# Serialising the GPSIMD set-up fills in a hand-synchronised PNA layer kernel

A Trainium2 kernel in raw Bass, reviewed for correctness before it was run.

## The reference

~~~python
import numpy as np
import jax
import jax.numpy as jnp
def _softmax(x, axis=-1):
    return jax.nn.softmax(x, axis=axis)
def _gelu(x):
    return jax.nn.gelu(x, approximate=True)
def _silu(x):
    return jax.nn.silu(x)
def _sigmoid(x):
    return jax.nn.sigmoid(x)
def _layernorm(x, axis=-1, eps=1e-05):
    m = jnp.mean(x, axis=axis, keepdims=True)
    v = jnp.var(x, axis=axis, keepdims=True)
    return (x - m) / jnp.sqrt(v + eps)
def _scatter_add(tgt, idx, src, axis=0):
    return tgt.at[idx].add(src)
def _segment_sum(src, seg, n):
    return jax.ops.segment_sum(src, seg, n)
kernel_name = 'mk_adj_resnorm_d1_adj_r2_c1aaba'
def setup_inputs(seed: int=0):
    np.random.seed(seed)
    _w = jnp.asarray
    def _rec_inputs():
        import jax
        import jax.numpy as jnp
        _gk = jax.random.key(seed)
        x = -0.003407 + 1.001 * jax.random.normal(jax.random.fold_in(_gk, 1), (32, 256, 64), jnp.float32)
        _a = jax.random.bernoulli(jax.random.fold_in(_gk, 2), 0.0625, (32, 256, 256))
        _a = jnp.logical_or(_a, jnp.swapaxes(_a, -1, -2))
        _a = jnp.logical_or(_a, jnp.eye(256, dtype=bool))
        _af = _a.astype(jnp.float32)
        adj = _af
        return (x, adj)
    x, adj = _rec_inputs()
    def _L0_gnn_setup():
        import jax, jax.numpy as jnp
        import numpy as np
        B, N, DIN, DOUT = (8, 128, 64, 64)
        AVG_D_LOG = 4.86
        EPS = 1e-05
        NEG_BIG = 1000000000.0
        N_AGG, N_SCALE = (4, 3)
        def _pna_forward(x, adj, W_pre, b_pre, W_post, b_post):
            n = adj.shape[1]
            h_i = jnp.broadcast_to(x[:, :, None, :], (x.shape[0], n, n, x.shape[-1]))
            h_j = jnp.broadcast_to(x[:, None, :, :], (x.shape[0], n, n, x.shape[-1]))
            h_cat = jnp.concatenate([h_i, h_j], axis=-1)
            h_mod = jnp.einsum('bnme,ed->bnmd', h_cat, W_pre) + b_pre
            deg = adj.sum(-1)
            deg_safe = jnp.maximum(deg, 1.0)[..., None]
            mask = (adj > 0)[..., None]
            s1 = jnp.einsum('bnm,bnmd->bnd', adj, h_mod)
            mean = s1 / deg_safe
            s2 = jnp.einsum('bnm,bnmd->bnd', adj, h_mod * h_mod)
            var = jax.nn.relu(s2 / deg_safe - mean * mean)
            std = jnp.sqrt(var + EPS)
            mx = jnp.max(jnp.where(mask, h_mod, -NEG_BIG), axis=2)
            mn = jnp.min(jnp.where(mask, h_mod, NEG_BIG), axis=2)
            m = jnp.concatenate([mean, mx, mn, std], axis=-1)
            log_deg = jnp.log(deg + 1.0)[..., None]
            amp = m * (log_deg / AVG_D_LOG)
            att = m * (AVG_D_LOG / jnp.maximum(log_deg, EPS))
            m_all = jnp.concatenate([m, amp, att], axis=-1)
            m_cat = jnp.concatenate([x, m_all], axis=-1)
            return jnp.einsum('bne,ed->bnd', m_cat, W_post) + b_post
        key = jax.random.key(seed)
        k1, k2, k3, k4, k5, k6 = jax.random.split(key, 6)
        inp = jax.random.normal(k1, (B, N, DIN), dtype=jnp.float32)
        adj = jax.random.randint(k2, (B, N, N), 0, 2).astype(jnp.float32)
        W_pre = jax.random.normal(k3, (2 * DIN, DIN), dtype=jnp.float32) / np.sqrt(2 * DIN)
        b_pre = jnp.zeros((DIN,), dtype=jnp.float32)
        post_in = (N_AGG * N_SCALE + 1) * DIN
        W_post = jax.random.normal(k4, (post_in, DOUT), dtype=jnp.float32) / np.sqrt(post_in)
        b_post = jnp.zeros((DOUT,), dtype=jnp.float32)
        return {'input': inp, 'adj': adj, 'W_pre': W_pre, 'b_pre': b_pre, 'W_post': W_post, 'b_post': b_post}
    _L0_gnn_all = _L0_gnn_setup()
    _L0_gnn_in = {k: v for k, v in _L0_gnn_all.items() if k in ('W_pre', 'b_pre', 'W_post', 'b_post')}
    del _L0_gnn_all
    return {'x': x, 'adj': adj, 'L0_gnn_W_pre': _L0_gnn_in['W_pre'], 'L0_gnn_b_pre': _L0_gnn_in['b_pre'], 'L0_gnn_W_post': _L0_gnn_in['W_post'], 'L0_gnn_b_post': _L0_gnn_in['b_post']}
def reference(x, adj, L0_gnn_W_pre, L0_gnn_b_pre, L0_gnn_W_post, L0_gnn_b_post):
    import jax
    import jax.numpy as jnp
    def _L0_gnn_ref(input, adj, W_pre, b_pre, W_post, b_post):
        import jax, jax.numpy as jnp
        import numpy as np
        B, N, DIN, DOUT = (8, 128, 64, 64)
        AVG_D_LOG = 4.86
        EPS = 1e-05
        NEG_BIG = 1000000000.0
        N_AGG, N_SCALE = (4, 3)
        def _pna_forward(x, adj, W_pre, b_pre, W_post, b_post):
            n = adj.shape[1]
            h_i = jnp.broadcast_to(x[:, :, None, :], (x.shape[0], n, n, x.shape[-1]))
            h_j = jnp.broadcast_to(x[:, None, :, :], (x.shape[0], n, n, x.shape[-1]))
            h_cat = jnp.concatenate([h_i, h_j], axis=-1)
            h_mod = jnp.einsum('bnme,ed->bnmd', h_cat, W_pre) + b_pre
            deg = adj.sum(-1)
            deg_safe = jnp.maximum(deg, 1.0)[..., None]
            mask = (adj > 0)[..., None]
            s1 = jnp.einsum('bnm,bnmd->bnd', adj, h_mod)
            mean = s1 / deg_safe
            s2 = jnp.einsum('bnm,bnmd->bnd', adj, h_mod * h_mod)
            var = jax.nn.relu(s2 / deg_safe - mean * mean)
            std = jnp.sqrt(var + EPS)
            mx = jnp.max(jnp.where(mask, h_mod, -NEG_BIG), axis=2)
            mn = jnp.min(jnp.where(mask, h_mod, NEG_BIG), axis=2)
            m = jnp.concatenate([mean, mx, mn, std], axis=-1)
            log_deg = jnp.log(deg + 1.0)[..., None]
            amp = m * (log_deg / AVG_D_LOG)
            att = m * (AVG_D_LOG / jnp.maximum(log_deg, EPS))
            m_all = jnp.concatenate([m, amp, att], axis=-1)
            m_cat = jnp.concatenate([x, m_all], axis=-1)
            return jnp.einsum('bne,ed->bnd', m_cat, W_post) + b_post
        return _pna_forward(input, adj, W_pre, b_pre, W_post, b_post)
    x = _layernorm(x + _L0_gnn_ref(x, adj, L0_gnn_W_pre, L0_gnn_b_pre, L0_gnn_W_post, L0_gnn_b_post), axis=-1)
    return x
_drawn_inputs = setup_inputs
def setup_inputs(seed=0):
    import zlib
    import numpy as np
    out = dict(_drawn_inputs(seed))
    spreads = {'L0_gnn_b_pre': (0.0, 0.1), 'L0_gnn_b_post': (0.0, 0.1)}
    factors = {}
    for name, (base, spread) in spreads.items():
        noise = np.random.default_rng([zlib.crc32(name.encode()), seed]).standard_normal(out[name].shape)
        drawn = base * np.exp(spread * noise) if base else spread * noise
        out[name] = jnp.asarray(drawn.astype(out[name].dtype))
    for name, factor in factors.items():
        out[name] = (out[name] * factor).astype(out[name].dtype)
    return out
~~~

## The kernel before

This version failed with a data race:

~~~text
RaceCondition: Serialization hazard (Pool instruction with Q7 core 0 writing SBUF partitions 64-79 then Pool instruction with Q7 core 4 writing SBUF partitions 64-79): the earlier instruction is Pool instruction #5 and engine Pool is only synchronized with Pool instructions through #4 when the current instruction issues; two Q7 cores both reading, or both writing, the same 16 SBUF partitions at the same time can corrupt data and hang the Pool engine (seen on trn2 hardware). Make the Pool engine wait for the earlier instruction's completion before it issues the current one.
Earlier instruction:
I-3168 :  PL Memset out=[dt.float32@w_pq_set+8256:[[128, 1], [1, 64]]] mode=Const constant=0  update:S[fills_done]++1
Current instruction:
I-3169 :  PL Memset out=[dt.float32@table0_set:[[1664, 128], [32, 52]]] mode=Const constant=3463342888  update:S[fills_done]++1
~~~

~~~python
from contextlib import ExitStack
import numpy as np
import concourse.bass as bass
from concourse import mybir
F32 = mybir.dt.float32
BF16 = mybir.dt.bfloat16
ALU = mybir.AluOpType
ACT = mybir.ActivationFunctionType
AX = mybir.AxisListType
P = 128
B, N, D = 32, 256, 64
H = N // P
K = 5
S = 2 ** K
TILES = P // S
GH = -(-P // K)
G = H * GH
R = G // TILES
PAD = GH * K
FILLS = -(-R // 2)
TFILLS = -(-R // 4)
J = 3
AVG_D_LOG = 4.86
EPS = 1e-05
EMPTY = -1e9
CH = 4
CHUNKS = B // CH
STATS = 9
STORE_LAG = 6
DEG_SMALL = 4
LOOP_FIRST, UNROLL = 4, 4
LOOP_TRIPS = (B - LOOP_FIRST) // UNROLL
def constants():
    sign = np.zeros((P, H, R // H + 1, P), np.int8)
    for g in range(G):
        k, r, j = g // GH, g // TILES, g % TILES
        for i in range(K):
            m = K * (g % GH) + i
            if m < P:
                for s in range(S):
                    sign[m, k, r - (R // H) * k, S * j + s] = 1 if s >> i & 1 else -1
    bias = np.array([[1.0 - bin(s % S).count("1")] for s in range(P)], np.float32)
    return np.eye(P, dtype=np.float32), sign.reshape(P, -1), bias
def pna_layer(nc, x, adj, w_pre, b_pre, w_post, b_post, ident_in, sign_in, bias_in, out):
    with ExitStack() as ctx:
        def sb(name, shape, dt=F32):
            return ctx.enter_context(nc.sbuf_tensor(name, shape, dt))
        def sem(name):
            return ctx.enter_context(nc.semaphore(name))
        ident = sb("ident", [P, P])
        sign_i = sb("sign_i", [P, H, R // H + 1, P], mybir.dt.int8)
        sign = sb("sign", [P, H, R // H + 1, P], BF16)
        hot_bias = sb("hot_bias", [P, 1])
        w_pq = sb("w_pq", [D + 1, 2 * D])
        w_qq = sb("w_qq", [D, 2 * D])
        w_pT = sb("w_pT", [D, D + 1])
        w_fold = sb("w_fold", [D, 2, J, D])
        w_sum = sb("w_sum", [D, J, D])
        w_x = sb("w_x", [D + 1, J, D])
        w_x0 = sb("w_x0", [D + 1, D])
        w_ms = sb("w_ms", [P, J, D])
        w_mx = sb("w_mx", [P, J, D])
        w_mean = sb("w_mean", [P, 3, J])
        adj_all = sb("adj_all", [P, 2, CH, H, N])
        deg = sb("deg", [P, B * H])
        deg1 = sb("deg1", [P, B * H])
        deg_safe = sb("deg_safe", [P, B * H])
        deg_inv = sb("deg_inv", [P, B * H])
        deg_part = sb("deg_part", [P, B * H])
        scaler = sb("scaler", [P, B * H, 2])
        x_in = [sb(f"x_in{i}", [P, H, D]) for i in range(2)]
        adj_in = [sb(f"adj_in{i}", [P, H, N]) for i in range(2)]
        adjT = [sb(f"adjT{i}", [P, H, N]) for i in range(2)]
        mask = [sb(f"mask{i}", [P, H, N], BF16) for i in range(2)]
        xT = [sb(f"xT{i}", [D + 1, H, PAD]) for i in range(4)]
        pq = [sb(f"pq{i}", [P, H, 3, D]) for i in range(2)]
        table = [sb(f"table{i}", [P, G, S]) for i in range(2)]
        tableT = [sb(f"tableT{i}", [P, R, P]) for i in range(2)]
        hot = [sb(f"hot{i}", [P, R, N]) for i in range(2)]
        acc = [sb(f"acc{i}", [P, TILES, N]) for i in range(2)]
        folded = sb("folded", [P, 2, N])
        best = [sb(f"best{i}", [P, N]) for i in range(2)]
        uv = [sb(f"uv{i}", [P, H, 2, D]) for i in range(2)]
        pool_a = sb("pool_a", [P, H, D])
        pool_b = sb("pool_b", [P, H, D])
        pool_c = sb("pool_c", [P, H, D])
        var = [sb(f"var{i}", [P, H, D]) for i in range(2)]
        ms = [sb(f"ms{i}", [P, H, 2, D]) for i in range(2)]
        msT = [sb(f"msT{i}", [P, H, P]) for i in range(2)]
        z = [sb(f"z{i}", [P, H, J, D]) for i in range(2)]
        zs = sb("zs", [P, H, 2, D])
        y1 = sb("y1", [P, H, D])
        y = [sb(f"y_out{i}", [P, H, D]) for i in range(2)]
        y_sq = sb("y_sq", [P, H, D])
        sumsq = sb("sumsq", [P, 2, H])
        root = sb("root", [P, 2, H])
        rstd = sb("rstd", [P, 2, H])
        result = [sb(f"result{i}", [P, H, D]) for i in range(2)]
        eps_col = sb("eps_col", [P, 1])
        ps_main = ctx.enter_context(nc.psum_tensor("ps_main", [P, TILES, 2, N], F32))
        ps_hot = [ctx.enter_context(nc.psum_tensor(f"ps_hot{i}", [P, 2, N], F32)) for i in range(2)]
        ps_a = ctx.enter_context(nc.psum_tensor("ps_a", [P, 4 * P], F32))
        ps_b = ctx.enter_context(nc.psum_tensor("ps_b", [P, 4 * P], F32))
        s_const = sem("const_loaded")
        s_x = [sem(f"x_loaded{i}") for i in range(2)]
        s_adj = [sem(f"adj_loaded{i}") for i in range(2)]
        s_all = [sem(f"adj_chunk_loaded{i}") for i in range(2)]
        s_out = [sem(f"stored{i}") for i in range(2)]
        s_fill = sem("fills_done")
        s_setup = sem("setup_step")
        s_setup_pe = sem("setup_pe")
        s_signs = sem("signs_ready")
        s_deg = sem("deg_step")
        s_log = sem("log_ready")
        s_adjT_ps = sem("adjT_in_psum")
        s_xT_ps = sem("xT_in_psum")
        s_q_ps = sem("q_in_psum")
        s_pq_ps = sem("pq_in_psum")
        s_tabT_ps = sem("tableT_in_psum")
        s_hot_ps = sem("hot_in_psum")
        s_sum_ps = sem("sums_in_psum")
        s_msT_ps = sem("msT_in_psum")
        s_z_ps = sem("z_in_psum")
        s_round = sem("round_in_psum")
        s_adjT = sem("adjT_ready")
        s_xT = sem("xT_ready")
        s_p = sem("p_ready")
        s_pq = sem("pq_ready")
        s_tabT = sem("tableT_ready")
        s_hot = sem("hot_ready")
        s_uv = sem("uv_ready")
        s_std = sem("std_ready")
        s_msT = sem("msT_ready")
        s_acc0 = sem("acc_started")
        s_z = sem("z_copied")
        s_sq = sem("sumsq_ready")
        s_root = sem("root_ready")
        s_tab = sem("table_step")
        s_acc = sem("acc_step")
        s_fold = sem("fold_step")
        s_rstd = sem("rstd_ready")
        s_go_x = sem("go_x_transposes")
        s_go_mask = sem("go_mask")
        s_go_var = sem("go_var")
        s_mask = sem("mask_ready")
        s_stat = sem("stats_step")
        s_y = sem("y_step")
        s_res = sem("result_ready")
        def wait(eng, s, value):
            if not isinstance(value, int) or value > 0:
                eng.wait_ge(s, value)
        def half(b, c):
            return 8 * b + (16 - 8 * (c % 2))
        def at(s, n):
            return isinstance(s, int) and s == n
        def steps(eng, one_step):
            def has(s):
                return "".join(n for i, n in enumerate("PQMZ") if 0 <= s - i < B)
            for s in range(LOOP_FIRST):
                one_step(s, s % 4, has(s))
            with eng.Fori(0, LOOP_TRIPS) as i:
                for u in range(UNROLL):
                    one_step(UNROLL * i + (LOOP_FIRST + u), u, "PQMZ")
            for s in range(B, B + 3):
                one_step(s, s % 4, has(s))
        x_rows = x.rearrange("b (p t) d -> b p t d", t=H)
        adj_rows = adj.rearrange("b (p t) m -> b p t m", t=H)
        out_rows = out.rearrange("b (p t) d -> b p t d", t=H)
        post = w_post[D:, :].rearrange("(j k d) o -> k d j o", j=J, k=4)
        CONST_LOADS = 15
        FILLED = 13
        SET_UP = 21
        DEG_FIRST = 1 + DEG_SMALL
        DEG_ALL = CHUNKS + 2 * DEG_SMALL
        block = ctx.enter_context(nc.Block())
        @block.sync
        def _(sp):
            def load(b, c):
                wait(sp, s_adjT_ps, b - 1)
                sp.dma_start(adj_in[c % 2][:], adj_rows[b]).then_inc(s_adj[c % 2], 16)
                wait(sp, s_xT_ps, b - 1)
                sp.dma_start(x_in[c % 2][:], x_rows[b]).then_inc(s_x[c % 2], 16)
            loads = [
                (ident[:], ident_in), (sign_i[:].rearrange("p a b c -> p (a b c)"), sign_in), (hot_bias[:], bias_in),
                (w_pq[0:D, 0:D], w_pre[0:D, :]), (w_pq[D:D + 1, 0:D], b_pre.rearrange("(a d) -> a d", a=1)),
                (w_pq[0:D, D:2 * D], w_pre[D:2 * D, :]), (w_qq[:, 0:D], w_pre[D:2 * D, :]),
                (w_x0[0:D, :], w_post[0:D, :]), (w_x0[D:D + 1, :], b_post.rearrange("(a d) -> a d", a=1)),
                (w_ms[0:D, :, :], post[0]), (w_ms[D:2 * D, :, :], post[3]),
                (w_mx[0:D, :, :], post[1]), (w_mx[D:2 * D, :, :], post[2]),
                (w_fold[:, 0, :, :], post[1]), (w_fold[:, 1, :, :], post[2]),
            ]
            assert len(loads) == CONST_LOADS
            sp.dma_start(*loads[0]).then_inc(s_const, 16)
            load(0, 0)
            for dst, src in loads[1:]:
                sp.dma_start(dst, src).then_inc(s_const, 16)
            load(1, 1)
            for c in range(CHUNKS):
                if c >= 2:
                    sp.wait_ge(s_deg, 1 if c == 2 else 1 + DEG_SMALL + c - 2)
                sp.dma_start(adj_all[:, c % 2], adj_rows[CH * c:CH * c + CH].rearrange("b p t m -> p b t m")) \
                    .then_inc(s_all[c % 2], 16)
                if c in (1, 3):
                    load((c + 3) // 2, (c + 3) // 2)
            def store(b, c):
                wait(sp, s_res, b + 1)
                sp.dma_start(out_rows[b], result[c % 2][:]).then_inc(s_out[c % 2], 16)
            for b in range(UNROLL, 2 * UNROLL):
                load(b, b % 4)
                if b >= STORE_LAG:
                    store(b - STORE_LAG, (b - STORE_LAG) % 4)
            with sp.Fori(0, B // UNROLL - 2) as i:
                for u in range(UNROLL):
                    load(UNROLL * i + (2 * UNROLL + u), u)
                    store(UNROLL * i + (2 * UNROLL + u - STORE_LAG), (u - STORE_LAG) % 4)
            for b in range(B - STORE_LAG, B):
                store(b, b % 4)
            for c in range(2):
                sp.wait_ge(s_out[c], 16 * B // 2)
        @block.tensor
        def _(pe):
            wait(pe, s_const, 16 * CONST_LOADS)
            wait(pe, s_fill, FILLED)
            pe.transpose(ps_b[0:D, 0:D + 1], w_pq[:, 0:D], ident[0:D + 1, 0:D + 1]).then_inc(s_setup_pe, 1)
            pe.wait_ge(s_setup, 2)
            pe.matmul(ps_b[0:D + 1, 0:J * D], w_pT[:], w_sum[:].rearrange("d j o -> d (j o)"), start=True, stop=True) \
                .then_inc(s_setup_pe, 1)
            def adj_transposes(b, c):
                wait(pe, s_adj[c % 2], half(b, c))
                wait(pe, s_pq, b)
                wait(pe, s_tabT, TFILLS * (b - 1))
                for k in range(H):
                    for t in range(H):
                        last = pe.transpose(ps_a[:, (k * H + t) * P:(k * H + t + 1) * P],
                                            adj_in[c % 2][:, t, k::H], ident[:])
                last.then_inc(s_adjT_ps, 1)
            def x_transposes(b, c):
                wait(pe, s_x[c % 2], half(b, c))
                wait(pe, s_adjT, b + 1)
                pe.sem_inc(s_go_x, 1)
                for t in range(H):
                    last = pe.transpose(ps_a[0:D, t * P:(t + 1) * P], x_in[c % 2][:, t, :], ident[:])
                last.then_inc(s_xT_ps, 1)
            def q_rows(b, c):
                wait(pe, s_xT, b + 1)
                wait(pe, s_tab, K * b)
                wait(pe, s_msT, b - 1)
                wait(pe, s_z, b - 2)
                pe.matmul(ps_b[:, 0:H * PAD], w_qq[:], xT[c % 4][0:D].rearrange("d t m -> d (t m)"),
                          start=True, stop=True).then_inc(s_q_ps, 1)
            def pq_nodes(b, c):
                wait(pe, s_xT, b + 1)
                wait(pe, s_tabT, TFILLS * (b - 1) + 2)
                for t in range(H):
                    last = pe.matmul(ps_a[:, t * P:(t + 1) * P], xT[c % 4][:, t, 0:P], w_pq[:], start=True, stop=True)
                last.then_inc(s_pq_ps, 1)
            def hot_rows(b, c, f):
                wait(pe, s_hot, FILLS * b + f - 1)
                for r in range(2 * f, min(2 * f + 2, R)):
                    ks = [k for k in range(H) if (R // H) * k <= r <= (R // H) * (k + 1)]
                    for k in ks:
                        last = pe.matmul(ps_hot[(c + f) % 2][:, r % 2, :], sign[:, k, r - (R // H) * k, :],
                                         mask[c % 2][:, k, :], start=(k == ks[0]), stop=(k == ks[-1]))
                last.then_inc(s_hot_ps, 1)
            def table_transposes(b, c, f, has):
                if f == 0 and "P" in has:
                    wait(pe, s_xT, b + 2)
                if f == 2 and "P" in has:
                    wait(pe, s_pq, b + 2)
                wait(pe, s_tabT, TFILLS * b + f)
                for r in range(4 * f, min(4 * f + 4, R)):
                    last = pe.transpose(ps_a[:, (r % 4) * P:(r % 4 + 1) * P],
                                        table[c % 2][:, TILES * r:TILES * r + TILES, :].rearrange("p g s -> p (g s)"),
                                        ident[:])
                last.then_inc(s_tabT_ps, 1)
            def neighbour_sums(b, c, has):
                wait(pe, s_adjT, b + 1)
                wait(pe, s_pq, b + 1)
                if "P" in has:
                    wait(pe, s_tab, K * (b + 2))
                wait(pe, s_z, b - 1)
                for t in range(H):
                    for k in range(H):
                        last = pe.matmul(ps_b[:, t * P:(t + 1) * P], adjT[c % 2][:, k, t * P:(t + 1) * P],
                                         pq[c % 2][:, k, 1:3, :].rearrange("p a d -> p (a d)"),
                                         start=(k == 0), stop=(k == H - 1))
                last.then_inc(s_sum_ps, 1)
            def round_(b, c, r):
                if r == 2:
                    wait(pe, s_acc0, b + 1)
                elif r > 2:
                    wait(pe, s_acc, (R - 1) * b + r - 2)
                else:
                    wait(pe, s_acc, (R - 1) * (b - 1) + R - 2 + r)
                if r == 0:
                    wait(pe, s_tabT, TFILLS * (b + 1))
                    wait(pe, s_hot, FILLS * (b + 1))
                for j in range(TILES):
                    last = pe.matmul(ps_main[:, j, (c + r) % 2, :], tableT[c % 2][S * j:S * j + S, r, :],
                                     hot[c % 2][S * j:S * j + S, r, :], start=True, stop=True)
                last.then_inc(s_round, 1)
            def ms_transposes(b, c):
                wait(pe, s_std, b + 1)
                for t in range(H):
                    last = pe.transpose(ps_b[:, t * P:(t + 1) * P], ms[c % 2][:, t].rearrange("p a d -> p (a d)"), ident[:])
                last.then_inc(s_msT_ps, 1)
            def z_nodes(b, c, has):
                wait(pe, s_z, b)
                if "M" in has:
                    wait(pe, s_msT, b + 2)
                wait(pe, s_fold, 2 * (b + 1))
                for t in range(H):
                    zt = ps_b[:, t * J * D:(t + 1) * J * D]
                    pe.matmul(zt, xT[c % 4][:, t, 0:P], w_x[:].rearrange("d j o -> d (j o)"), start=True, stop=False)
                    pe.matmul(zt, msT[c % 2][:, t, :], w_ms[:].rearrange("d j o -> d (j o)"), start=False, stop=False)
                    last = pe.matmul(zt, best[c % 2][:, t * P:(t + 1) * P], w_mx[:].rearrange("d j o -> d (j o)"),
                                     start=False, stop=True)
                last.then_inc(s_z_ps, 1)
            def one_step(s, c, has):
                p, q, m, n = s, s - 1, s - 2, s - 3
                if at(s, 1):
                    pe.wait_ge(s_signs, 1)
                if at(s, 3):
                    pe.wait_ge(s_setup, SET_UP)
                for r in range(R):
                    if "M" in has:
                        round_(m, c - 2, r)
                    if "P" in has and r == 0:
                        adj_transposes(p, c)
                    if "Q" in has and r % 2 == 0:
                        if r == 0:
                            wait(pe, s_mask, s)
                        hot_rows(q, c - 1, r // 2)
                    if "M" in has and r == 2:
                        wait(pe, s_uv, s - 1)
                        ms_transposes(m, c - 2)
                    if "P" in has and r == 2:
                        x_transposes(p, c)
                    if "Z" in has and r == 3:
                        z_nodes(n, c - 3, has)
                    if "Q" in has and r in (3, 5, 8, 10):
                        f = (3, 5, 8, 10).index(r)
                        if f == 0:
                            wait(pe, s_tab, K * s)
                        table_transposes(q, c - 1, f, has)
                    if "P" in has and r == 4:
                        q_rows(p, c)
                    if "P" in has and r == 6:
                        pq_nodes(p, c)
                    if "Q" in has and r == 11:
                        neighbour_sums(q, c - 1, has)
            pe.wait_ge(s_setup, 3)
            steps(pe, one_step)
        @block.scalar
        def _(act):
            def adjT_copy(b, c):
                wait(act, s_adjT_ps, b + 1)
                wait(act, s_sum_ps, b - 1)
                wait(act, s_mask, b - 1)
                nc.scalar.activation(adjT[c % 2][:].rearrange("p k n -> p (k n)"), ps_a[:], ACT.Copy).then_inc(s_adjT, 1)
            def xT_copy(b, c):
                wait(act, s_xT_ps, b + 1)
                wait(act, s_z_ps, b - 3)
                nc.scalar.activation(xT[c % 4][0:D, :, 0:P], ps_a[0:D, 0:H * P].rearrange("p (t m) -> p t m", t=H),
                                     ACT.Copy).then_inc(s_xT, 1)
            def pq_copy(b, c):
                wait(act, s_pq_ps, b + 1)
                wait(act, s_sum_ps, b - 1)
                wait(act, s_stat, STATS * (b - 1))
                src = ps_a[:, 0:H * P].rearrange("p (t a d) -> p t a d", t=H, a=2)
                nc.scalar.activation(pq[c % 2][:, :, 0:2, :], src, ACT.Copy).then_inc(s_p, 1)
                nc.scalar.activation(pq[c % 2][:, :, 2, :], src[:, :, 1, :], ACT.Square).then_inc(s_pq, 1)
            def hot_copy(b, c, f):
                wait(act, s_hot_ps, FILLS * b + f + 1)
                if f == 0:
                    wait(act, s_round, R * (b - 1))
                n = min(2, R - 2 * f)
                nc.scalar.activation(hot[c % 2][:, 2 * f:2 * f + n, :], ps_hot[(c + f) % 2][:, 0:n, :], ACT.Relu,
                                     bias=hot_bias[:, 0:1]).then_inc(s_hot, 1)
            def tableT_copy(b, c, f):
                wait(act, s_tabT_ps, TFILLS * b + f + 1)
                n = min(4, R - 4 * f)
                nc.scalar.activation(tableT[c % 2][:, 4 * f:4 * f + n, :],
                                     ps_a[:, 0:n * P].rearrange("p (r m) -> p r m", m=P), ACT.Copy).then_inc(s_tabT, 1)
            def uv_copy(b, c):
                wait(act, s_sum_ps, b + 1)
                wait(act, s_stat, STATS * (b - 1))
                for t in range(H):
                    last = nc.scalar.activation(uv[c % 2][:, t].rearrange("p a d -> p (a d)"), ps_b[:, t * P:(t + 1) * P],
                                                ACT.Copy, scale=deg_inv[:, bass.ds(H * b + t, 1)])
                last.then_inc(s_uv, 1)
            def std_root(b, c):
                wait(act, s_stat, STATS * (b + 1))
                nc.scalar.activation(ms[c % 2][:, :, 1, :], var[c % 2][:], ACT.Sqrt, bias=eps_col[:, 0:1]) \
                    .then_inc(s_std, 1)
            def msT_copy(b, c):
                wait(act, s_msT_ps, b + 1)
                wait(act, s_z_ps, b - 1)
                nc.scalar.activation(msT[c % 2][:].rearrange("p t n -> p (t n)"), ps_b[:, 0:H * P], ACT.Copy) \
                    .then_inc(s_msT, 1)
            def start_acc(b, c):
                wait(act, s_round, R * b + 1)
                wait(act, s_fold, 2 * (b - 1))
                nc.scalar.activation(acc[c % 2][:], ps_main[:, :, c % 2, :], ACT.Copy).then_inc(s_acc0, 1)
            def z_copy(b, c):
                wait(act, s_z_ps, b + 1)
                wait(act, s_y, 3 * (b - 1))
                nc.scalar.activation(z[c % 2][:].rearrange("p t j o -> p (t j o)"), ps_b[:, 0:H * J * D], ACT.Copy) \
                    .then_inc(s_z, 1)
            def square_sums(b, c):
                wait(act, s_y, 3 * (b + 1))
                wait(act, s_root, b - 1)
                for t in range(H):
                    nc.scalar.activation(y_sq[:, t, :], y[c % 2][:, t, :], ACT.Square, accum_out=sumsq[:, c % 2, t:t + 1]) \
                        .then_inc(s_sq, 1)
            def norm_root(b, c):
                wait(act, s_sq, H * (b + 1))
                wait(act, s_rstd, b - 1)
                nc.scalar.activation(root[:, c % 2, :], sumsq[:, c % 2, :], ACT.Sqrt, bias=eps_col[:, 0:1],
                                     scale=1.0 / D).then_inc(s_root, 1)
            def logs(first, last, count):
                wait(act, s_deg, count)
                nc.scalar.activation(scaler[:, first:last, 0], deg1[:, first:last], ACT.Ln).then_inc(s_log, 1)
            def one_step(s, c, has):
                p, q, m, n = s, s - 1, s - 2, s - 3
                if at(s, 1):
                    logs(0, H * CH, DEG_FIRST)
                if at(s, 3):
                    logs(H * CH, H * B, DEG_ALL)
                for r in range(R):
                    if "M" in has and r == 0:
                        start_acc(m, c - 2)
                    if "P" in has and r == 0:
                        adjT_copy(p, c)
                    if "Q" in has and r % 2 == 0:
                        hot_copy(q, c - 1, r // 2)
                    if "M" in has and r == 1:
                        std_root(m, c - 2)
                    if "P" in has and r == 2:
                        xT_copy(p, c)
                    if "M" in has and r == 2:
                        msT_copy(m, c - 2)
                    if "Z" in has and r == 3:
                        z_copy(n, c - 3)
                    if "Q" in has and r in (3, 5, 8, 10):
                        tableT_copy(q, c - 1, (3, 5, 8, 10).index(r))
                    if "P" in has and r == 6:
                        pq_copy(p, c)
                    if "Z" in has and r == 7:
                        square_sums(n, c - 3)
                    if "Z" in has and r == 8:
                        norm_root(n, c - 3)
                    if "Q" in has and r == 11:
                        uv_copy(q, c - 1)
            act.wait_ge(s_const, 16 * CONST_LOADS)
            act.wait_ge(s_fill, FILLED)
            nc.scalar.activation(sign[:], sign_i[:], ACT.Copy).then_inc(s_signs, 1)
            steps(act, one_step)
        @block.vector
        def _(dve):
            def table_step(b, c, i):
                if i == 0:
                    wait(dve, s_q_ps, b + 1)
                    wait(dve, s_tabT_ps, TFILLS * (b - 1))
                wait(dve, s_tab, K * b + i)
                low = table[c % 2][:, :, 0:1 << i]
                node = ps_b[:, 0:H * PAD].rearrange("p (g i) -> p g i", i=K)[:, :, i:i + 1].to_broadcast([P, G, 1 << i])
                nc.vector.tensor_tensor(table[c % 2][:, :, 1 << i:2 << i], low, node, ALU.max).then_inc(s_tab, 1)
            def take_round(b, c, r):
                wait(dve, s_round, R * b + r + 1)
                if r == 1:
                    wait(dve, s_acc0, b + 1)
                else:
                    wait(dve, s_acc, (R - 1) * b + r - 1)
                nc.vector.tensor_tensor(acc[c % 2][:], ps_main[:, :, (c + r) % 2, :], acc[c % 2][:], ALU.max) \
                    .then_inc(s_acc, 1)
            def fold(b, c):
                wait(dve, s_acc, (R - 1) * (b + 1))
                wait(dve, s_z_ps, b - 1)
                wait(dve, s_fold, 2 * b)
                a = acc[c % 2]
                nc.vector.tensor_tensor(folded[:], a[:, 0:2, :], a[:, 2:4, :], ALU.max).then_inc(s_fold, 1)
                wait(dve, s_fold, 2 * b + 1)
                nc.vector.tensor_tensor(best[c % 2][:], folded[:, 0, :], folded[:, 1, :], ALU.max).then_inc(s_fold, 1)
            def norm_inverse(b, c):
                wait(dve, s_root, b + 1)
                wait(dve, s_res, b - 1)
                nc.vector.reciprocal(rstd[:, c % 2, :], root[:, c % 2, :]).then_inc(s_rstd, 1)
            done = [0]
            def degree_chunk(c):
                wait(dve, s_all[c % 2], 16 * (c // 2 + 1))
                nc.vector.tensor_reduce(deg[:, H * CH * c:H * CH * (c + 1)], adj_all[:, c % 2].rearrange("p b t m -> p (b t) m"),
                                        AX.X, ALU.add).then_inc(s_deg, 1)
                done[0] += 1
            def degree_small(a, b):
                for out_, op in ((deg1, lambda: nc.vector.tensor_scalar(deg1[:, a:b], deg[:, a:b], 1.0, None, ALU.add)),
                                 (deg_safe, lambda: nc.vector.tensor_scalar(deg_safe[:, a:b], deg[:, a:b], 1.0, None, ALU.max)),
                                 (deg_inv, lambda: nc.vector.reciprocal(deg_inv[:, a:b], deg_safe[:, a:b])),
                                 (deg_part, lambda: nc.vector.tensor_tensor(deg_part[:, a:b], deg[:, a:b], deg_inv[:, a:b],
                                                                            ALU.mult))):
                    dve.wait_ge(s_deg, done[0])
                    op().then_inc(s_deg, 1)
                    done[0] += 1
            def inverse_logs(a, b, n):
                dve.wait_ge(s_log, 3 * n + 1)
                nc.vector.tensor_scalar(scaler[:, a:b, 1], scaler[:, a:b, 0], EPS, None, ALU.max).then_inc(s_log, 1)
                dve.wait_ge(s_log, 3 * n + 2)
                nc.vector.reciprocal(scaler[:, a:b, 1], scaler[:, a:b, 1]).then_inc(s_log, 1)
            setups = [0]
            def link(ins):
                setups[0] += 1
                ins.then_inc(s_setup, 1)
                dve.wait_ge(s_setup, setups[0])
            def setup_weights():
                dve.wait_ge(s_const, 16 * CONST_LOADS)
                dve.wait_ge(s_fill, FILLED)
                dve.wait_ge(s_setup_pe, 1)
                link(nc.vector.tensor_copy(w_pT[:], ps_b[0:D, 0:D + 1]))
                link(nc.vector.tensor_tensor(w_sum[:], w_fold[:, 0], w_fold[:, 1], ALU.add))
                dve.wait_ge(s_setup_pe, 2)
                link(nc.vector.tensor_copy(w_x[:], ps_b[0:D + 1, 0:J * D].rearrange("d (j o) -> d j o", j=J)))
                link(nc.vector.tensor_tensor(w_x0[0:D, :], w_x0[0:D, :], ident[0:D, 0:D], ALU.add))
                link(nc.vector.tensor_tensor(w_x[:, 0, :], w_x[:, 0, :], w_x0[:], ALU.add))
                link(nc.vector.tensor_scalar(w_mx[D:2 * D], w_mx[D:2 * D], -1.0, None, ALU.mult))
                for i, w in enumerate((w_x, w_ms, w_mx)):
                    k = w.shape[0]
                    link(nc.vector.tensor_scalar(w[:, 1, :], w[:, 1, :], 1.0 / AVG_D_LOG, None, ALU.mult))
                    link(nc.vector.tensor_scalar(w[:, 2, :], w[:, 2, :], AVG_D_LOG, None, ALU.mult))
                    link(nc.vector.tensor_reduce(w_mean[0:k, i, :], w[:], AX.X, ALU.add))
                    link(nc.vector.tensor_scalar(w_mean[0:k, i, :], w_mean[0:k, i, :], 1.0 / D, None, ALU.mult))
                    link(nc.vector.tensor_tensor(w[:], w[:], w_mean[0:k, i, :].unsqueeze(2).to_broadcast([k, J, D]),
                                                 ALU.subtract))
            def one_step(s, c, has):
                p, q, m, n = s, s - 1, s - 2, s - 3
                if at(s, 1):
                    degree_chunk(0)
                    degree_small(0, H * CH)
                    inverse_logs(0, H * CH, 0)
                for r in range(R):
                    if "M" in has and r:
                        take_round(m, c - 2, r)
                    if "P" in has and 5 <= r < 5 + K:
                        table_step(p, c, r - 5)
                    if "Z" in has and r == 9:
                        norm_inverse(n, c - 3)
                    if at(s, 2) and r % 2 == 0 and 2 <= r:
                        degree_chunk(r // 2)
                        if r // 2 == 6:
                            degree_chunk(7)
                            degree_small(H * CH, H * B)
                    if at(s, 3) and r == 4:
                        inverse_logs(H * CH, H * B, 1)
                if "M" in has:
                    fold(m, c - 2)
            setup_weights()
            steps(dve, one_step)
        @block.gpsimd
        def _(pool):
            nc.gpsimd.memset(w_pq[D:D + 1, D:2 * D], 0.0).then_inc(s_fill, 1)
            nc.gpsimd.memset(table[0][:, :, 0:1], EMPTY).then_inc(s_fill, 1)
            nc.gpsimd.memset(table[1][:, :, 0:1], EMPTY).then_inc(s_fill, 1)
            nc.gpsimd.memset(eps_col[:], EPS).then_inc(s_fill, 1)
            for i in range(4):
                nc.gpsimd.memset(xT[i][0:D, :, P:PAD], 0.0).then_inc(s_fill, 1)
                nc.gpsimd.memset(xT[i][D:D + 1], 1.0).then_inc(s_fill, 1)
            pool.wait_ge(s_const, 16 * CONST_LOADS)
            nc.gpsimd.tensor_scalar(w_qq[:, D:2 * D], w_qq[:, 0:D], -1.0, None, ALU.mult).then_inc(s_fill, 1)
            def neighbours(b, c):
                wait(pool, s_adjT, b + 1)
                wait(pool, s_hot_ps, FILLS * (b - 1))
                pool.sem_inc(s_go_mask, 1)
                nc.gpsimd.tensor_scalar(mask[c % 2][:], adjT[c % 2][:], 0.0, None, ALU.is_gt).then_inc(s_mask, 1)
            def statistics(b, c):
                wait(pool, s_uv, b + 1)
                wait(pool, s_msT_ps, b - 1)
                wait(pool, s_std, b - 1)
                u, v = uv[c % 2][:, :, 0, :], uv[c % 2][:, :, 1, :]
                p, mean = pq[c % 2][:, :, 0, :], ms[c % 2][:, :, 0, :]
                part = deg_part[:, bass.ds(H * b, H)].unsqueeze(2).to_broadcast([P, H, D])
                tensors = ((pool_a[:], p, part, ALU.mult), (mean, pool_a[:], u, ALU.add),
                           (pool_a[:], p, pool_a[:], ALU.subtract), (pool_b[:], mean, u, ALU.add),
                           (pool_b[:], pool_a[:], pool_b[:], ALU.mult), (pool_c[:], u, u, ALU.mult),
                           (pool_c[:], v, pool_c[:], ALU.subtract), (pool_c[:], pool_c[:], pool_b[:], ALU.add))
                for i, (dst, a, b_, op) in enumerate(tensors):
                    wait(pool, s_stat, STATS * b + i)
                    nc.gpsimd.tensor_tensor(dst, a, b_, op).then_inc(s_stat, 1)
                wait(pool, s_stat, STATS * b + len(tensors))
                pool.sem_inc(s_go_var, 1)
                nc.gpsimd.tensor_scalar(var[c % 2][:], pool_c[:], 0.0, None, ALU.max).then_inc(s_stat, 1)
            def scaled_sum(b, c):
                wait(pool, s_z, b + 1)
                wait(pool, s_y, 3 * b)
                scale = scaler[:, bass.ds(H * b, H), :].unsqueeze(3).to_broadcast([P, H, 2, D])
                nc.gpsimd.tensor_tensor(zs[:], z[c % 2][:, :, 1:3, :], scale, ALU.mult).then_inc(s_y, 1)
                wait(pool, s_y, 3 * b + 1)
                nc.gpsimd.tensor_tensor(y1[:], z[c % 2][:, :, 0, :], zs[:, :, 0, :], ALU.add).then_inc(s_y, 1)
                wait(pool, s_y, 3 * b + 2)
                wait(pool, s_res, b - 1)
                nc.gpsimd.tensor_tensor(y[c % 2][:], y1[:], zs[:, :, 1, :], ALU.add).then_inc(s_y, 1)
            def normalise(b, c):
                wait(pool, s_rstd, b + 1)
                wait(pool, s_out[c % 2], half(b, c) - 16)
                nc.gpsimd.tensor_tensor(result[c % 2][:], y[c % 2][:], rstd[:, c % 2, :].unsqueeze(2).to_broadcast([P, H, D]),
                                        ALU.mult).then_inc(s_res, 1)
            def one_step(s, c, has):
                if "P" in has:
                    neighbours(s, c)
                if at(s, 3):
                    pool.wait_ge(s_log, 6)
                    pool.wait_ge(s_deg, DEG_ALL)
                if "Z" in has:
                    scaled_sum(s - 3, c - 3)
                    normalise(s - 3, c - 3)
                if "Q" in has:
                    if at(s, 1):
                        pool.wait_ge(s_deg, DEG_FIRST)
                    statistics(s - 1, c - 1)
            steps(pool, one_step)
_INS = ["x", "adj", "L0_gnn_W_pre", "L0_gnn_b_pre", "L0_gnn_W_post", "L0_gnn_b_post"]
def kernel(**inputs):
    import numpy as _np
    import concourse.bacc as _bacc
    from concourse import mybir as _mybir
    from concourse.bass_utils import run_bass_kernel_spmd as _run
    nc = _bacc.Bacc("TRN2", target_bir_lowering=False, num_devices=1)
    arrays, args = {}, []
    given = [(name, inputs[name]) for name in _INS] + list(zip(("ident", "sign", "bias"), constants()))
    for name, a in given:
        a = _np.ascontiguousarray(a)
        arrays[f"in_{name}_dram"] = a
        args.append(nc.dram_tensor(f"in_{name}_dram", a.shape, _mybir.dt.from_np(a.dtype), kind="ExternalInput").ap())
    args.append(nc.dram_tensor("out_0_dram", (B, N, D), F32, kind="ExternalOutput").ap())
    pna_layer(nc, *args)
    r = _run(nc, [arrays], core_ids=[0])
    return r.results[0]["out_0_dram"]
~~~

## The change

The kernel runs a PNA graph layer plus residual and layer norm over 32 graphs as a four-stage software pipeline on all engines. Neighbour max and min come from subset tables picked by one-hot matmuls. The change gathers the twelve GPSIMD memsets into one list and makes each wait on `s_fill` for the one before it. No two Pool cores can then write the same 16 partitions at once. The thirteenth fill, the negated `w_qq` half, follows a wait for all twelve, and an assert ties the list length to `FILLED`.

~~~diff
--- before.py
+++ after.py
@@ -555,17 +555,19 @@
             setup_weights()
             steps(dve, one_step)
         @block.gpsimd
         def _(pool):
-            nc.gpsimd.memset(w_pq[D:D + 1, D:2 * D], 0.0).then_inc(s_fill, 1)
-            nc.gpsimd.memset(table[0][:, :, 0:1], EMPTY).then_inc(s_fill, 1)
-            nc.gpsimd.memset(table[1][:, :, 0:1], EMPTY).then_inc(s_fill, 1)
-            nc.gpsimd.memset(eps_col[:], EPS).then_inc(s_fill, 1)
+            fills = [(w_pq[D:D + 1, D:2 * D], 0.0), (eps_col[:], EPS),
+                     (table[0][:, :, 0:1], EMPTY), (table[1][:, :, 0:1], EMPTY)]
             for i in range(4):
-                nc.gpsimd.memset(xT[i][0:D, :, P:PAD], 0.0).then_inc(s_fill, 1)
-                nc.gpsimd.memset(xT[i][D:D + 1], 1.0).then_inc(s_fill, 1)
+                fills += [(xT[i][0:D, :, P:PAD], 0.0), (xT[i][D:D + 1], 1.0)]
+            for i, (dst, value) in enumerate(fills):
+                wait(pool, s_fill, i)
+                nc.gpsimd.memset(dst, value).then_inc(s_fill, 1)
+            pool.wait_ge(s_fill, len(fills))
             pool.wait_ge(s_const, 16 * CONST_LOADS)
             nc.gpsimd.tensor_scalar(w_qq[:, D:2 * D], w_qq[:, 0:D], -1.0, None, ALU.mult).then_inc(s_fill, 1)
+            assert len(fills) + 1 == FILLED
             def neighbours(b, c):
                 wait(pool, s_adjT, b + 1)
                 wait(pool, s_hot_ps, FILLS * (b - 1))
                 pool.sem_inc(s_go_mask, 1)
~~~

## The check

The check is the build for the chip, then a run in the instruction-level simulator with its race detector on. The run must end, and the outputs must be finite and agree with the reference within bounds. The ways it can end:

A. it passes
B. a data race: two accesses to the same memory (SBUF, PSUM or DRAM) that nothing orders, a PSUM bank conflict among them
C. a semaphore race: a wait that different increments can meet, or an increment or clear that is not ordered with a wait and can change what the wait sees
D. deadlock or hang: instructions wait on each other for ever, whether the build finds the cycle, the simulator stops, or the run times out
E. NaN or inf turns up in an output or on the way
F. wrong values: finite, but they differ from the reference by more than the check allows
G. a read of memory that was never written or still holds another tile's data, or an access out of bounds
H. the build refuses the kernel: no space, an operand or instruction that the hardware rules do not allow, or a check of the builder such as low-precision accumulation
I. the chip stops the program with an error

## The review, before the run

**Pool set-up.** The list holds 4 + 8 = 12 memsets. `wait(pool, s_fill, i)` orders fill i behind fill i-1. `pool.wait_ge(s_fill, len(fills))` covers the last one, at partition 64. `w_qq` makes 13 = `FILLED`, the value PE, ACT and DVE wait for. Later Pool work starts at partition 0, so each core stays on its own partitions. The reported hazard is closed.

**Loads and degrees.** `load(b)` waits for the transposes of b-2, so `adj_in`, `x_in` and their semaphores have one transfer in flight. Chunk 3 waits `s_deg` 6 and chunk 7 waits 10, matching 5 + k for chunk k. The total is 16 = `DEG_ALL`. SP's blocked loads need only earlier steps, so there is no cycle. `half(b, c)` gives 16, 16, 32, 32. Safe.

**Set-up weights.** There are 6 + 15 links = 21 = `SET_UP`. Residual, both biases and the centring are folded in before use. Safe.

**`ps_a`.** The order is adj, x, table 0, table 1, pq, table 2, table 3. Each writer waits for the previous ACT copy (`s_adjT`, `s_xT`, `s_tabT`, `s_pq`). Safe.

**`ps_b`.** ms, z, q and sums each wait for the preceding reader (`s_uv`, `s_msT`, `s_z`, `s_tab`), in the tail steps too. Safe.

**`ps_hot`.** The two tensors are two banks, and fill f waits for the copy of fill f-2. Safe.

**SBUF double buffers.** `mask`, `hot`, `pq`, `uv`, `ms`, `var`, `z`, `y`, `root`, `rstd` and `result` each have a wait on the b-2 reader, direct or transitive. `tableT` relies on PE order, with `s_tabT_ps` coming after the old rounds. `xT` has four slots guarded by `s_z_ps`. Safe.

**Numerics.** A subset matches exactly when the signed sum plus `hot_bias` is 1. Pad nodes have sign 0, so their subsets reach at most 0. Row r = 6 takes both halves. Variance algebra, scalers and node order agree with the reference. Self-loops keep `EMPTY` out of the result.

**Least trusted: `ps_main`.** It is `[P, TILES, 2, N]` fp32. One j spans 2 × 256 × 4 = 2048 bytes, exactly one bank. The parity index therefore selects a half of the same bank, and every round touches all four banks. The layout keeps the four row tiles in separate banks but puts both pipeline slots in each.

The waits protect only bytes. For r > 2, `wait(pe, s_acc, (R - 1) * b + r - 2)` says that `take_round(r-2)` is done. `take_round(r-1)` may still be reading. DVE then reads `ps_main[:, :, (c + r) % 2, :]` in banks that PE is writing, on the same partitions and with nothing ordering the two.

It appears first at step 2, b = 0. `start_acc` on ACT reads round 0 once `s_round` is 1. PE's round 1 waits for `s_acc >= 12*(-1) + 11 + 1 = 0`, which is skipped. Round 1 does not wait for `s_acc0`; only round 2 does. PE's write and ACT's read share banks unordered, and DVE inherits the pattern for every later round. Round 0 of the next graph likewise waits only for take 11, while take 12 may be reading.

The Trainium skill's PSUM page says different engines collide on a bank and 32-partition quadrant even at disjoint columns, and tells authors to guard by bank. The earlier stop came on Pool's second fill, so that run shows nothing about this part. A detector fine enough to track Q7 cores probably tracks banks. If it compares bytes only, the kernel should pass.

A remedy is to have each round wait for the previous round's reader. Moving parity to an outer dimension would separate the slots, but it would put two row tiles in one bank.

Chances: A 0.29, B 0.59, C 0.02, D 0.03, E 0.01, F 0.02, G 0.01, H 0.02, I 0.01.

Forecast: B.

## The result

The version failed with a data race.

~~~text
PsumBankConflict: PSUM bank conflict (core 0): Activation READ(ps_main) and the earlier PE WRITE(ps_main) both use PSUM bank 0, partitions 0-31, and nothing orders them: the earlier instruction is PE instruction #62 and engine Activation is only synchronized with PE instructions through #55. Two engines may not access one 2048-byte PSUM bank within the same 32-partition quadrant at the same time, reads included and whether or not their bytes overlap (here partitions 0-127 on PE and 0-127 on Activation): the bank is one single-ported RAM per partition and the hardware does not arbitrate. On trn2 the NEFF runs to completion and NRT reports TRAINIUM_NC_ERROR_TYPE_PSUM_COLLISION (NRT_EXEC_COMPLETED_WITH_ERR, code 1004), a colliding read can return corrupted data and a colliding Activation or DVE write is mostly dropped; measured for every pairing of a PE write, an Activation read or write and a DVE read or write in one block, clean across quadrants and across banks. Order the two with a semaphore wait, or put them on different banks. (neuron-cc's scheduler fences such pairs, in a pass concourse does not run; Tile serializes the accesses to each PSUM bank.)
Prior Instruction I-333 :  PE Matmult out=[dt.float32@ps_main_set+256:[[2048, 128], [1, 256]]] in=[dt.float32@hot0_set+256:[[3328, 32], [1, 256]], dt.float32@tableT0_set+128:[[1664, 32], [1, 128]]] start_tensor_calc=True stop_tensor_calc=True tile_size=(32, 128) tile_position=(0, 0) 
Current Instruction I-1724 : ACT Activation wait:S[round_in_psum]>=1 out=[dt.float32@acc0_set:[[1024, 128], [1, 1024]]] in=[dt.float32@ps_main_set:[[2048, 128], [512, 4], [1, 256]], 0, 1, 0] func=ActivationFunctionType.Copy  update:S[acc_started]++1
~~~

## The repair

A later version passed the same check. Against the failing version:

~~~diff
--- before.py
+++ after.py
@@ -17,6 +17,7 @@
 G = H * GH
 R = G // TILES
 PAD = GH * K
+MAIN = 2 * -(-R // 2)
 FILLS = -(-R // 2)
 TFILLS = -(-R // 4)
 J = 3
@@ -77,7 +78,7 @@
         table = [sb(f"table{i}", [P, G, S]) for i in range(2)]
         tableT = [sb(f"tableT{i}", [P, R, P]) for i in range(2)]
         hot = [sb(f"hot{i}", [P, R, N]) for i in range(2)]
-        acc = [sb(f"acc{i}", [P, TILES, N]) for i in range(2)]
+        acc = [sb(f"acc{i}", [P, 2, 2, N]) for i in range(2)]
         folded = sb("folded", [P, 2, N])
         best = [sb(f"best{i}", [P, N]) for i in range(2)]
         uv = [sb(f"uv{i}", [P, H, 2, D]) for i in range(2)]
@@ -97,7 +98,7 @@
         rstd = sb("rstd", [P, 2, H])
         result = [sb(f"result{i}", [P, H, D]) for i in range(2)]
         eps_col = sb("eps_col", [P, 1])
-        ps_main = ctx.enter_context(nc.psum_tensor("ps_main", [P, TILES, 2, N], F32))
+        ps_main = [ctx.enter_context(nc.psum_tensor(f"ps_main{i}", [P, 2, 2, N], F32)) for i in range(2)]
         ps_hot = [ctx.enter_context(nc.psum_tensor(f"ps_hot{i}", [P, 2, N], F32)) for i in range(2)]
         ps_a = ctx.enter_context(nc.psum_tensor("ps_a", [P, 4 * P], F32))
         ps_b = ctx.enter_context(nc.psum_tensor("ps_b", [P, 4 * P], F32))
@@ -285,19 +286,21 @@
                                          pq[c % 2][:, k, 1:3, :].rearrange("p a d -> p (a d)"),
                                          start=(k == 0), stop=(k == H - 1))
                 last.then_inc(s_sum_ps, 1)
-            def round_(b, c, r):
-                if r == 2:
+            def look_up(b, c, f):
+                if f == 2:
                     wait(pe, s_acc0, b + 1)
-                elif r > 2:
-                    wait(pe, s_acc, (R - 1) * b + r - 2)
+                elif f > 2:
+                    wait(pe, s_acc, (MAIN - 1) * b + f - 2)
                 else:
-                    wait(pe, s_acc, (R - 1) * (b - 1) + R - 2 + r)
-                if r == 0:
+                    wait(pe, s_acc, (MAIN - 1) * (b - 1) + MAIN - 2 + f)
+                if f == 0:
                     wait(pe, s_tabT, TFILLS * (b + 1))
                     wait(pe, s_hot, FILLS * (b + 1))
-                for j in range(TILES):
-                    last = pe.matmul(ps_main[:, j, (c + r) % 2, :], tableT[c % 2][S * j:S * j + S, r, :],
-                                     hot[c % 2][S * j:S * j + S, r, :], start=True, stop=True)
+                for r in range(2 * (f // 2), min(2 * (f // 2) + 2, R)):
+                    for j in range(2):
+                        tile = slice(S * (2 * (f % 2) + j), S * (2 * (f % 2) + j + 1))
+                        last = pe.matmul(ps_main[f % 2][:, j, r % 2, :], tableT[c % 2][tile, r, :], hot[c % 2][tile, r, :],
+                                         start=True, stop=True)
                 last.then_inc(s_round, 1)
             def ms_transposes(b, c):
                 wait(pe, s_std, b + 1)
@@ -322,9 +325,9 @@
                     pe.wait_ge(s_signs, 1)
                 if at(s, 3):
                     pe.wait_ge(s_setup, SET_UP)
-                for r in range(R):
+                for r in range(MAIN):
                     if "M" in has:
-                        round_(m, c - 2, r)
+                        look_up(m, c - 2, r)
                     if "P" in has and r == 0:
                         adj_transposes(p, c)
                     if "Q" in has and r % 2 == 0:
@@ -373,7 +376,7 @@
             def hot_copy(b, c, f):
                 wait(act, s_hot_ps, FILLS * b + f + 1)
                 if f == 0:
-                    wait(act, s_round, R * (b - 1))
+                    wait(act, s_round, MAIN * (b - 1))
                 n = min(2, R - 2 * f)
                 nc.scalar.activation(hot[c % 2][:, 2 * f:2 * f + n, :], ps_hot[(c + f) % 2][:, 0:n, :], ACT.Relu,
                                      bias=hot_bias[:, 0:1]).then_inc(s_hot, 1)
@@ -399,9 +402,9 @@
                 nc.scalar.activation(msT[c % 2][:].rearrange("p t n -> p (t n)"), ps_b[:, 0:H * P], ACT.Copy) \
                     .then_inc(s_msT, 1)
             def start_acc(b, c):
-                wait(act, s_round, R * b + 1)
+                wait(act, s_round, MAIN * b + 1)
                 wait(act, s_fold, 2 * (b - 1))
-                nc.scalar.activation(acc[c % 2][:], ps_main[:, :, c % 2, :], ACT.Copy).then_inc(s_acc0, 1)
+                nc.scalar.activation(acc[c % 2][:], ps_main[0][:], ACT.Copy).then_inc(s_acc0, 1)
             def z_copy(b, c):
                 wait(act, s_z_ps, b + 1)
                 wait(act, s_y, 3 * (b - 1))
@@ -427,7 +430,7 @@
                     logs(0, H * CH, DEG_FIRST)
                 if at(s, 3):
                     logs(H * CH, H * B, DEG_ALL)
-                for r in range(R):
+                for r in range(MAIN):
                     if "M" in has and r == 0:
                         start_acc(m, c - 2)
                     if "P" in has and r == 0:
@@ -467,19 +470,20 @@
                 node = ps_b[:, 0:H * PAD].rearrange("p (g i) -> p g i", i=K)[:, :, i:i + 1].to_broadcast([P, G, 1 << i])
                 nc.vector.tensor_tensor(table[c % 2][:, :, 1 << i:2 << i], low, node, ALU.max).then_inc(s_tab, 1)
             def take_round(b, c, r):
-                wait(dve, s_round, R * b + r + 1)
+                wait(dve, s_round, MAIN * b + r + 1)
                 if r == 1:
                     wait(dve, s_acc0, b + 1)
                 else:
-                    wait(dve, s_acc, (R - 1) * b + r - 1)
-                nc.vector.tensor_tensor(acc[c % 2][:], ps_main[:, :, (c + r) % 2, :], acc[c % 2][:], ALU.max) \
-                    .then_inc(s_acc, 1)
+                    wait(dve, s_acc, (MAIN - 1) * b + r - 1)
+                n = min(2, R - 2 * (r // 2))
+                a = acc[c % 2][:, :, 0:n, :]
+                nc.vector.tensor_tensor(a, ps_main[r % 2][:, :, 0:n, :], a, ALU.max).then_inc(s_acc, 1)
             def fold(b, c):
-                wait(dve, s_acc, (R - 1) * (b + 1))
+                wait(dve, s_acc, (MAIN - 1) * (b + 1))
                 wait(dve, s_z_ps, b - 1)
                 wait(dve, s_fold, 2 * b)
                 a = acc[c % 2]
-                nc.vector.tensor_tensor(folded[:], a[:, 0:2, :], a[:, 2:4, :], ALU.max).then_inc(s_fold, 1)
+                nc.vector.tensor_tensor(folded[:], a[:, 0], a[:, 1], ALU.max).then_inc(s_fold, 1)
                 wait(dve, s_fold, 2 * b + 1)
                 nc.vector.tensor_tensor(best[c % 2][:], folded[:, 0, :], folded[:, 1, :], ALU.max).then_inc(s_fold, 1)
             def norm_inverse(b, c):
@@ -536,7 +540,7 @@
                     degree_chunk(0)
                     degree_small(0, H * CH)
                     inverse_logs(0, H * CH, 0)
-                for r in range(R):
+                for r in range(MAIN):
                     if "M" in has and r:
                         take_round(m, c - 2, r)
                     if "P" in has and 5 <= r < 5 + K:
~~~

## Which parts matter

Each of these was run through the same check:

- only the part of the repair at lines 20 to 80 (from `FILLS = -(-R // 2)`) of the failing version: was refused by the build ("IndexError: slice (Some(2), Some(4), None) for dimension 1 is out of range [0, 2] for [128, 2, 2, 256] /   line 557, in _: steps(dve, one_step) /   line 161, in steps: one_step(s, s % 4, has(s))")
- the repair without its part at lines 482 to 539 (from `nc.vector.tensor_tensor(folded[:], a[:, 0:2, :], a[:, 2:4, :], ALU.max`) of the failing version: was refused by the build ("IndexError: slice (Some(2), Some(4), None) for dimension 1 is out of range [0, 2] for [128, 2, 2, 256] /   line 560, in _: steps(dve, one_step) /   line 161, in steps: one_step(s, s % 4, has(s))")

## Why

The fault is in the layout of `ps_main`, a line the change did not touch: `nc.psum_tensor("ps_main", [P, TILES, 2, N], F32)`. With `N = 256`, one parity slot of one tile is 256 × 4 = 1024 bytes. The two slots of a tile are therefore the two halves of one 2048-byte bank. Tile j has bank j to itself, but every round writes all four banks, whichever parity it uses.

The waits in `round_` are those of a double buffer: a round waits for the reader of the round two before it. That protects the bytes of a slot, but the other slot in the same bank may still be read.

The tool's pair can be counted out.

- PE issues 2 set-up instructions and 9 in step 0.
- Step 1 has 9 for graph 1, 14 hot-row matmuls, 13 table transposes and 4 neighbour sums. That makes 51.
- Step 2 begins with round 0 of graph 0, #52 to #55. Then come four adjacency transposes, #56 to #59, and two hot-row matmuls, #60 and #61.
- #62 is round 1, tile j = 0. The operands agree: `hot0_set+256` and `tableT0_set+128` are row 1, and `ps_main_set+256` is the second half of bank 0.

`start_acc` for graph 0 waits for `round_in_psum` >= 1. That count is raised by #55, hence "only synchronized with PE instructions through #55". It then reads the first half of all four banks.

In the other direction, round 1 waits for `s_acc` at 12 × (-1) + 11 + 1 = 0, which `wait` drops. Only round 2 waits for `s_acc0`. The transposes and hot rows in between wait only for an input load and for counts raised in earlier steps. So the PE write and the ACT read share bank 0 unordered, with no byte in common.

By the code, the same holds between PE and DVE. Round r >= 2 may write while `take_round` of r-1 reads, and round 0 of the next graph may write while round 12 is read. The run stopped before reaching those.

The repair makes `ps_main` two tensors of `[P, 2, 2, N]`, two banks each. `look_up(f)` writes only `ps_main[f % 2]`. It computes up to two table rows for tiles 2(f % 2) and 2(f % 2) + 1, one tile per bank. The waits keep their lag of two, and now f-2 is the last user of the same banks. `take_round` reads one pair of banks while PE writes the other.

This is a cure. The overlap stays, but on separate banks, and no two row tiles share a bank. PSUM is still exactly eight banks: 4 + 2 + 1 + 1.

The rest of the repair is bookkeeping for the new split. `MAIN` (14 look-ups instead of 13 rounds) replaces `R` in the round counts and step loops. `acc` becomes `[P, 2, 2, N]`, `take_round` trims the last odd row with `n`, and `fold` takes `a[:, 0]` and `a[:, 1]`.

The two partial runs settle little. Both were refused with an IndexError because the new `acc` shape met the old `a[:, 2:4, :]`. They show that those two edits belong together, and nothing about the race. No run isolates the split of `ps_main`; that it is the curing part follows from the code and the message.

A smaller repair would keep the layout and make each round wait for the reader of the round just before it: `s_acc` at 12b for r = 0, `s_acc0` at b + 1 for r = 1, and `s_acc` at 12b + r - 1 after that. It would give up the overlap. Not run.

The Pool change did its work as far as the run shows. The earlier hazard, on the first two fills, did not come back, and this run reached step 2.

## On a chip

It could do harm on a chip whenever the two accesses meet in time. The tool message and the Trainium skill's PSUM page both say that such a pair raises `PSUM_COLLISION` (code 1004) and that the colliding read can return wrong data, which would enter `acc` and could change the max/min results. No chip run is shown, so how often the accesses would meet is unknown.

## The review in hindsight

The review forecast B and named the pair the tool reported: round 1 of graph 0 on PE against `start_acc` on ACT in step 2. Two steps decided it. One was the size sum, "2 × 256 × 4 = 2048 bytes, exactly one bank". The other was evaluating the wait at b = 0, where 12*(-1) + 11 + 1 = 0 is skipped. It also refused to take the earlier stop on Pool's second fill as evidence for later code.

One real gap lies in the remedies. It offered an extra wait, or moving parity outward, and said the latter "would put two row tiles in one bank". That is right for a slot that holds all four tiles of one row; the gap is that no other split was considered. The repair found a third layout, with two tiles and two rows per slot, which separates the slots and keeps one tile per bank.

## What to carry to other kernels

For each double-buffered PSUM tensor, compute the byte stride of the slot index. If both slots fall in one 2048-byte bank, a wait that lags by two does not keep engines apart, even though no byte is shared. The Trainium skill's PSUM page gives the unit to guard: bank and 32-partition quadrant. Evaluate such waits for the first trip, where a count of zero or less means no wait at all. When a run stopped early on one fault, review the code behind that stop as untested.
